# A change to a kernel

A Trainium2 kernel in raw Bass. Each change is traced through the code before it is run; then its result is given, and at the end why.

## The inputs

From the reference program:

~~~python
kernel_name = 'mk_gnn_resnorm_d4_gnn_r8_561e7b'
~~~

The reference program's inputs, by name, type and shape:

~~~text
x: float32 [12500, 16]
src: int32 [412500]
dst: int32 [412500]
edge_attr_16: float32 [412500, 16]
edge_type_8: int32 [412500]
L0_gnn_edge_emb: float32 [8, 256]
L0_gnn_w_ih: float32 [48, 16]
L0_gnn_w_hh: float32 [48, 16]
L0_gnn_b_ih: float32 [48]
L0_gnn_b_hh: float32 [48]
L1_gnn_We: float32 [16, 256]
L1_gnn_be: float32 [256]
L1_gnn_bias: float32 [16]
L2_gnn_W1: float32 [8, 16, 16]
L2_gnn_root1: float32 [16, 16]
L2_gnn_b1: float32 [16]
L2_gnn_W2: float32 [8, 16, 16]
L2_gnn_root2: float32 [16, 16]
L2_gnn_b2: float32 [16]
L3_gnn_W1: float32 [64, 32]
L3_gnn_b1: float32 [64]
L3_gnn_W2: float32 [16, 64]
L3_gnn_b2: float32 [16]
~~~

## The kernel

This version passes the check below. Parts that the changes do not touch are left out, as marked.

~~~python
from contextlib import ExitStack, contextmanager
import concourse.bass as bass
import concourse.mybir as mybir
import numpy as np
F32, I32, BF16 = mybir.dt.float32, mybir.dt.int32, mybir.dt.bfloat16
F16, F8, I16 = mybir.dt.float16, mybir.dt.float8e4, mybir.dt.int16
ALU = mybir.AluOpType
ACT = mybir.ActivationFunctionType
AX = mybir.AxisListType
P = 128
N_NODES = 12500
N_EDGES = 412500
# ... lines 13 to 24 left out
Q = 4
QUADS = -(-BLOCKS // Q)
C = 5
SPARE = 3
FIFTH = 3277
RING = 8
# ... lines 31 to 34 left out
NT = GROUPS + 1
# ... lines 36 to 64 left out
    sb = lambda name, shape, dt=F32: ctx.enter_context(nc.sbuf_tensor(name, shape, dt))
# ... lines 66 to 74 left out
    m.upper_b = sb("upper_b", [P, P], BF16)
    m.ones_b = sb("ones_b", [P, P], BF16)
# ... lines 77 to 87 left out
    m.last = sb("last", [1, BLOCKS], I32)
# ... lines 89 to 108 left out
    sb = lambda name, shape, dt=F32: ctx.enter_context(nc.sbuf_tensor(name, shape, dt))
# ... lines 110 to 127 left out
def load_and_constants(nc, m, e, a, tables, rec, spills):
    with ExitStack() as ctx:
        sb = lambda name, shape, dt=F32: ctx.enter_context(nc.sbuf_tensor(name, shape, dt))
# ... lines 131 to 147 left out
        span = sb("span", [BLOCKS, 8])
        span_i = sb("span_i", [BLOCKS, 4], I32)
        odd = sb("odd", [1, 2], I32)
        need = sb("need", [1, QUADS, Q])
# ... lines 152 to 163 left out
        rows_ready, cols_in_psum, cols_taken, w0_in_psum, ends_ready, ends_in_psum, span_ready, span_in_psum = (
            sem(n) for n in ("rows_ready", "cols_in_psum", "cols_taken", "w0_in_psum", "ends_ready", "ends_in_psum",
# ... lines 166 to 168 left out
        with nc.Block() as block:
            @block.sync
            def _(sp):
# ... lines 172 to 183 left out
                whole = (BLOCKS - 1) * P
                sp.dma_start(m.x[:, 0:BLOCKS - 1, 0:D],
                             a["x"][0:whole, :].rearrange("(b p) f -> p b f", p=P)).then_inc(x_in, 16)
                sp.dma_start(m.x[0:LAST_NODES, BLOCKS - 1, 0:D], a["x"][whole:N_NODES, :]).then_inc(x_in, 16)
# ... lines 188 to 191 left out
                for r in rec:
                    sp.dma_start(r[0:SLOTS, :].rearrange("(b p j) f -> p b (j f)", p=P, j=NT),
                                 wide_zero[:, :].unsqueeze(1).to_broadcast([P, QUADS, NT * RW])).then_inc(zeroed, 16)
                    n += 1
                for spill in spills:
                    w = spill.shape[1]
                    sp.dma_start(spill.rearrange("(b p) f -> p b f", p=P),
                                 wide_zero[:, 0:w].unsqueeze(1).to_broadcast([P, BLOCKS + 1, w])).then_inc(zeroed, 16)
# ... lines 200 to 202 left out
            def small_loads():
# ... lines 204 to 232 left out
                for p in range(3):
                    for side in range(2):
                        at = (3 * side + p) * (D + 1)
                        for n in range(2):
                            part = (n + side) % 2
# ... lines 238 to 280 left out
            def _(pe):
                pe.wait_ge(consts_made, 4)
                with pe.Fori(0, LOAD_GROUPS) as j:
                    pe.wait_ge(rows_ready, j + 1)
# ... lines 285 to 301 left out
            def _(dve):
                v = nc.vector
                count = [0]
                def link(ins):
                    count[0] += 1
                    ins.then_inc(dve_step, 1)
                    dve.wait_ge(dve_step, count[0])
# ... lines 309 to 322 left out
                with dve.Fori(0, LOAD_GROUPS) as j:
# ... lines 324 to 326 left out
                    last.then_inc(rows_ready, 1)
# ... lines 328 to 336 left out
                link(v.tensor_tensor(has2[:, :, :], per_tile(tmax), per_block(m.first), ALU.is_ge))
# ... lines 338 to 343 left out
                v.tensor_copy(m.w0a[:, 0:3 * D], ps_w[:, :])
                dve.wait_ge(ends_in_psum, 1)
                link(v.tensor_reduce(span[:, 0:2], ps_e[0:BLOCKS, :, :], AX.X, ALU.max))
                link(v.tensor_scalar(span[:, 2:3], span[:, 1:2], -1.0, T_BIG, ALU.mult, ALU.add))
                link(v.tensor_scalar(span[:, 2:3], span[:, 2:3], float(REAL_TILES - 1), None, ALU.min))
                link(v.tensor_scalar(span[:, 0:1], span[:, 0:1], float(REAL_TILES), None, ALU.min))
                link(v.tensor_tensor(span[:, 3:4], span[:, 0:1], span[:, 2:3], ALU.subtract))
# ... lines 351 to 360 stand in the diff
                v.tensor_copy(start_tile[:, :, :].rearrange("a n q -> a (n q)")[:, 0:BLOCKS], ps_s[0:1, 1, 0:BLOCKS])
                link(v.tensor_copy(need[:, :, :].rearrange("a n q -> a (n q)")[:, 0:BLOCKS], ps_s[0:1, 2, 0:BLOCKS]))
                v.memset(sofar[0][:, 0:1], 0.0)
                link(v.tensor_reduce(sofar[0][:, 1:QUADS + 1], need[:, :, :], AX.X, ALU.max))
                link(v.tensor_scalar(limit[:, :], sofar[0][:, 1:QUADS + 1], -float(C), float(TILES - C), ALU.mult, ALU.add))
                v.tensor_tensor(m.quad_tile0[:, :, :], start_tile[:, :, :],
                                limit[:, :].unsqueeze(2).to_broadcast([1, QUADS, Q]), ALU.min)
# ... lines 368 to 410 left out
                link(v.tensor_copy(m.upper_b[:, :], m.upper[:, :]))
                v.memset(m.ones_b[:, :], 1.0)
def sort_pass(nc, m, e, attr, rec, lines, stream, tail):
    with ExitStack() as ctx:
        sb = lambda n, shape, dt=F32: ctx.enter_context(nc.sbuf_tensor(f"sort_{n}", shape, dt))
        pb = lambda n, shape: ctx.enter_context(nc.psum_tensor(f"sort_{n}", shape, F32))
        sem = ctx.enter_context(stage_semaphores(nc, "sort"))
        ring = sb("ring", [P, RING, Q, C, RW])
        idx = sb("idx", [P, RING, Q, C], I32)
        keys = sb("keys", [P, RING, Q, C])
        key_bias = sb("key_bias", [P, QUADS, Q])
        hot_all = sb("hot", [P, 2, 2, Q // 2 * (C + 1) * NT], BF16)
        hots_of = hot_all.rearrange("p a w (q c g) -> p a w q c g", q=Q // 2, c=C + 1)
        row_first = sb("row_first", [P, QUADS])
# ... lines 425 to 435 stand in the diff
        recb = sb("recb", [P, 2, NT, RW])
        cols = sb("cols", [P, 2, 2, 3, NT], F16)
        square = sb("square", [P, 2, NT])
        cols_t = sb("cols_t", [3 * NT, 2, P], F16)
        rows = [sb(f"rows{h}", [3, NT, 2, P], F16) for h in range(2)]
        window = sb("window", [3, SPREAD + 1, P], F16)
# ... lines 442 to 452 left out
        hi1 = [ends_room[:, hi_at + h * SORT_SHARE * BLOCKS:hi_at + (h + 1) * SORT_SHARE * BLOCKS]
               .rearrange("p (t n) -> p t n", n=BLOCKS) for h in range(2)]
        HALF = Q // 2
        ps_count = pb("ps_count", [P, 2, 2, 512])
        ps_sums = ps_count[:, :, :, 0:HALF * (C + 1) * NT].rearrange("p a w (q c g) -> p a w q c g", q=HALF, c=C + 1)
        ps_before = ps_sums[:, :, :, :, 0:C, :]
# ... lines 459 to 479 stand in the diff
        landed = [m.dma_sem(f"sort_landed{k}") for k in range(2)]
# ... lines 481 to 487 stand in the diff
        SEL_T = SPREAD * ROW_GROUPS
        GROUPS_ALL = SEL_T + ROW_GROUPS
        MIDDLE = SPREAD * P // 2
        def quad_range(eng, n):
            i0 = eng.value_load(m.quad_steps[0:1, bass.ds(n, 1)], min_val=0, max_val=1 << 20)
            i1 = eng.value_load(m.quad_steps[0:1, bass.ds(n + 1, 1)], min_val=1, max_val=1 << 20)
            return i0, i1
# ... lines 495 to 497 left out
        def all_steps(eng):
            i0 = eng.value_load(m.quad_steps[0:1, QUADS:QUADS + 1], min_val=1, max_val=1 << 20)
            i1 = eng.value_load(m.quad_steps[0:1, QUADS + 1:QUADS + 2], min_val=RING, max_val=1 << 20)
            return i0, i1
# ... lines 502 to 505 left out
        def place_of(i):
            return bass.ds(i & (RING - 1), 1)
# ... lines 508 to 514 left out
        with nc.Block() as block:
            @block.sync
            def _(sp):
                edges = attr.rearrange("(t p) f -> p t f", p=P)
                def load_attrs(n):
                    i0, i1 = quad_range(sp, n)
                    t0 = first_tiles(sp, n)
                    with sp.Fori(i0, i1) as i:
                        sp.wait_ge(attr_in, i * (16 * Q))
                        sp.sem_inc(sp_passed, 1)
                        sp.wait_ge(scattered, i + 1)
                        sp.sem_inc(sp_passed, 1)
                        for q in range(Q):
                            sp.dma_start(ring[:, place_of(i), q, :, 0:D].squeeze(1),
                                         edges[:, tiles(t0[q] + local(i, i0) * C, C), :]).then_inc(attr_in, 16)
                def load_records(b, n, q):
                    sp.wait_ge(rec_in, b * 16)
                    sp.sem_inc(sp_passed, 1)
                    sp.wait_ge(built, b + 1)
                    sp.sem_inc(sp_passed, 1)
# ... lines 535 to 537 left out
                def lay_rows(b, h):
                    sp.wait_ge(cols_taken, b + 1)
                    sp.sem_inc(sp_passed, 1)
                    sp.wait_ge(rows_ready, b * GROUPS_ALL + GROUPS_ALL)
                    sp.sem_inc(sp_passed, 1)
                    sp.dma_start(lines[h].rearrange("r j w n -> (r j) w n"), cols_t[:, :, :]).then_inc(lines_out, 16)
                    sp.wait_ge(lines_out, b * 16 + 16)
                    sp.sem_inc(sp_passed, 1)
                    sp.dma_start(rows[h][0:3, :, :, :], lines[h]).then_inc(rows_in[h], 16)
                def store(b, h):
                    sp.wait_ge(built, b + 1 + 2)
                    sp.sem_inc(sp_passed, 1)
                    sp.wait_ge(rows_taken, b * GROUPS_ALL + GROUPS_ALL + 2)
                    sp.sem_inc(sp_passed, 1)
                    sp.wait_ge(stored, b * 32 + 64)
                    sp.sem_inc(sp_passed, 1)
                    sp.dma_start(stream[bass.ds(b, 1), :, :].squeeze(0), made[:, h, 0:ST_CODE // 2]).then_inc(stored, 16)
                    sp.dma_start(tail[bass.ds(b, 1), :, :].squeeze(0), made[:, h, ST_CODE // 2:]).then_inc(stored, 16)
                def move_blocks(n, blocks):
                    _, i1 = quad_range(sp, n)
                    sp.wait_ge(scattered, i1 + RING)
                    sp.sem_inc(sp_passed, 1)
# ... lines 560 to 574 left out
                i0, i1 = all_steps(sp)
                with sp.Fori(i0, i1) as i:
                    sp.wait_ge(attr_in, i * (16 * Q))
                    sp.sem_inc(sp_passed, 1)
                    sp.wait_ge(scattered, i + 1)
                    sp.sem_inc(sp_passed, 1)
                    for q in range(Q):
                        sp.dma_start(ring[:, place_of(i), q, :, 0:D].squeeze(1), edges[:, 0:C, :]).then_inc(attr_in, 16)
# ... lines 583 to 591 left out
            def _(pool):
                _, end = all_steps(pool)
                with pool.Fori(0, end, RING) as u:
                    for s in range(RING):
                        pool.wait_ge(fields_ready, u + s + 1)
                        pool.sem_inc(passed, 1)
                        pool.wait_ge(attr_in, u * (16 * Q) + (s + 1) * (16 * Q))
                        pool.sem_inc(passed, 1)
                        pool.wait_ge(idx_ready, u + s + 1)
                        pool.sem_inc(passed, 1)
                        for c in range(C):
                            at = s * C + c
                            pool.wait_ge(landed[at & 1], u * (16 * Q * C // 2) + (at >> 1) * (16 * Q))
                            if c == 1:
                                pool.sem_inc(scattered, 1)
                            else:
                                pool.sem_inc(passed, 1)
# ... lines 609 to 612 left out
                for k in range(2):
                    pool.wait_ge(landed[k], end * (16 * Q * C // 2))
                    pool.sem_inc(passed, 1)
                pool.sem_inc(scattered, 1)
            @block.scalar
            def _(act):
                act.sem_inc(scattered, RING - 1)
                act.wait_ge(ring_made, READY)
                def make_keys(n, i, tile, t0):
# ... lines 622 to 624 left out
                    last.then_inc(keys_ready, 1)
                def prepare(n):
                    i0, i1 = quad_range(act, n)
                    t0 = first_tiles(act, n)
                    act.wait_ge(scattered, i0 + 1)
                    if not isinstance(n, int):
                        act.wait_ge(hot_made, i0 + n)
                    make_keys(n, i0, 0, t0)
                    with act.Fori(i0, i1) as i:
                        for q in range(Q):
                            now = tiles(t0[q] + local(i, i0) * C, C)
                            last = nc.scalar.copy(ring[:, place_of(i), q, :, D + 1:D + 5].squeeze(1), e.fields[:, now, :])
                        last.then_inc(fields_ready, 1)
                        act.wait_ge(scattered, i + 2)
                        make_keys(n, i + 1, local(i + 1, i0) * C, t0)
                def pads():
                    i0, i1 = all_steps(act)
                    with act.Fori(i0, i1) as i:
                        act.wait_ge(scattered, i + 1)
                        nc.scalar.copy(ring[:, place_of(i), 0, :, D + 1:D + 5].squeeze(1), e.fields[:, 0:C, :]).then_inc(fields_ready, 1)
# ... lines 645 to 648 left out
                def take_rows(b, h):
                    act.wait_ge(stored, b * 32 + 32)
                    act.sem_inc(act_passed, 1)
                    now = hots(h)
                    by_window = now[:, 0:GROUPS * SPREAD * P].rearrange("p (j k n) -> p j k n", k=SPREAD, n=P)
                    for n in range(GROUPS_ALL):
                        w, first, count = tiles_of(n)
                        act.wait_ge(rows_ready, b * GROUPS_ALL + (n + 1 + 2 * GROUPS_ALL))
# ... lines 657 to 666 left out
                        nc.scalar.activation(out, row_bank(n)[:, 0:count, :], ACT.Relu, bias=window_bias[:, w:w + 1],
                                             saturate=False).then_inc(rows_taken, 1)
# ... lines 669 to 683 left out
            def _(pe):
                mm = nc.tensor.matmul
                def count(a):
                    now = bass.ds(a & 1, 1)
                    pe.wait_ge(hot_made, a + 1)
                    pe.wait_ge(taken, a + 1)
                    for w in range(2):
                        mm(ps_count[:, now, w, 0:HALF * (C + 1) * NT].squeeze(1), m.upper_b[:, :],
                           hot_all[:, now, w, :].squeeze(1), start=True, stop=False, skip_group_check=True)
                        for d in range(1, C + 1):
                            last = mm(ps_sums[:, now, w, :, d:C + 1, :].squeeze(1), m.ones_b[:, :],
                                      hots_of[:, now, w, :, 0:C + 1 - d, :].squeeze(1), start=False, stop=d == C,
                                      skip_group_check=True)
# ... lines 697 to 712 stand in the diff
                    pe.wait_ge(codes_made, b + 1)
                    pe.wait_ge(cols_taken, b)
                    for what in range(2):
                        last = mm(ps_cols[:, what, :], cols[:, h, what, :, :].rearrange("p r j -> p (r j)"), m.ident_h[:, :],
                                  start=True, stop=True, skip_group_check=True)
                    last.then_inc(cols_turned, 1)
                def spread(b, h, turns):
                    pe.wait_ge(rows_in[h], turns * 16 + 16)
                    pe.sem_inc(pe_passed, 1)
                    for n in range(GROUPS_ALL):
                        w, first, count = tiles_of(n)
                        what = int(w >= SPREAD)
                        pe.wait_ge(rows_taken, b * GROUPS_ALL + max(n - len(row_banks) + 3, 2))
# ... lines 726 to 729 left out
                        last.then_inc(rows_ready, 1)
# ... lines 731 to 740 left out
                pe.sem_inc(rows_ready, 2 * GROUPS_ALL)
# ... lines 742 to 753 left out
                        turn_cols(b + 1, (b + 1) & 1)
                    spread(b, b & 1, b >> 1)
                    count_sources(b, b & 1)
                mm(hist, m.zeros[:, 0:P], m.zeros[:, 0:BLOCKS], start=False, stop=True, skip_group_check=True)\
                    .then_inc(hist_done, 1)
            @block.vector
# ... lines 760 to 766 stand in the diff
                for c in range(C):
                    spare = SPARE - 1 if c == C - 1 else c & 1
                    for made_of in (trash, none):
                        v.tensor_scalar(made_of[:, :, c], m.trash_row[:, :].to_broadcast([P, Q]), float(spare * P), None,
                                        ALU.add).then_inc(ring_made, 1)
                v.tensor_scalar(row_first[:, :], m.first[:, 0:QUADS], float(NT), None, ALU.mult).then_inc(ring_made, 1)
                for q in range(Q):
                    v.tensor_scalar(key_bias[:, :, q], m.minus_first[:, 0:QUADS], 3.0 * NT, -float(q * P * NT), ALU.mult, ALU.add)\
                        .then_inc(ring_made, 1)
                laid = [0]
                def link(ins):
                    laid[0] += 1
                    ins.then_inc(line_made, 1)
                    dve.wait_ge(line_made, laid[0])
# ... lines 781 to 795 left out
                dve.sem_inc(counted, 2)
                dve.sem_inc(taken, 2)
                dve.sem_inc(rows_taken, 2)
                dve.sem_inc(built, 2)
                def find(i, n):
                    a = i + n
                    now = bass.ds(a & 1, 1)
                    dve.wait_ge(counted, a + 1)
                    dve.wait_ge(keys_ready, a + 1)
                    shape = [P, Q, C, NT]
                    v.tensor_tensor(hots_of[:, now, :, :, 0:C, :].squeeze(1).rearrange("p w q c g -> p (w q) c g"),
                                    keys[:, place_of(i), :, :].squeeze(1).unsqueeze(3).to_broadcast(shape),
                                    row[:, :].unsqueeze(1).unsqueeze(1).to_broadcast(shape), ALU.is_equal).then_inc(hot_made, 1)
# ... lines 809 to 814 stand in the diff
                        done[0] += 1
                        ins.then_inc(step, 1)
                        return done[0]
                    def need(number):
                        dve.wait_ge(step, number)
                    dve.wait_ge(counted, a + 3)
                    halves = lambda x: x.rearrange("p (w q) c g -> p w q c g", w=2)
                    for w in range(2):
                        n_before = made_one(v.tensor_tensor(
                            halves(before[:, :, :, :])[:, w, :, :, :], ps_before[:, now, w, :, :, :].squeeze(1),
                            base[:, w * HALF:(w + 1) * HALF, :].unsqueeze(2).to_broadcast([P, HALF, C, NT]), ALU.add))
                    n_off = made_one(v.tensor_scalar(off[:, :, :], my_keys, row[:, 0:1], None, ALU.subtract))
                    need(n_before)
                    v.tensor_tensor(base[:, :, :].rearrange("p (w q) g -> p w q g", w=2),
                                    base[:, :, :].rearrange("p (w q) g -> p w q g", w=2),
                                    ps_total[:, now, :, :, :].squeeze(1), ALU.add).then_inc(taken, 1)
                    n_mine = made_one(v.tensor_tensor(before[:, :, :, :], before[:, :, :, :],
                                                      hots_of[:, now, :, :, 0:C, :].squeeze(1)
                                                      .rearrange("p w q c g -> p (w q) c g"), ALU.mult))
                    need(n_off)
                    n_inside = made_one(v.tensor_scalar(inside[:, :, :], off[:, :, :], 0.0, None, ALU.is_ge))
                    need(n_mine)
                    n_rank = made_one(v.tensor_reduce(rank[:, :, :], before[:, :, :, :], AX.X, ALU.add))
                    need(n_inside)
# ... lines 839 to 868 stand in the diff
                    v.memset(base[:, :, :], 0.0)
                    v.tensor_scalar(row[:, :], m.iota[:, 0:NT], row_first[:, bass.ds(n, 1)], None, ALU.add)\
# ... lines 871 to 879 stand in the diff
                    dve.wait_ge(ends_summed, b + 1)
                    dve.sem_inc(dve_passed, 1)
                    for k, (out, w) in enumerate(((hi1, BLOCKS), (lo1, P))):
                        shape = [P, SORT_SHARE, w]
                        last = v.tensor_tensor(out[h], sources[:, h, k, :].unsqueeze(2).to_broadcast(shape),
                                               m.iota[:, 0:w].unsqueeze(1).to_broadcast(shape), ALU.is_equal, saturate=False)
                    last.then_inc(ends_made, 1)
                def columns(b, h):
# ... lines 888 to 890 left out
                    v.tensor_scalar(x[:, 0, :], recb[:, h, :, D + 1:D + 2].squeeze(2), -float(MIDDLE), None, ALU.add)
# ... lines 892 to 897 left out
                    v.tensor_tensor(cols[:, h, :, 1, :], square[:, :, :], cols[:, h, :, 0, :], ALU.subtract).then_inc(codes_made, 1)
                def build(b, h):
                    now = hots(h)
# ... lines 901 to 916 left out
                    dve.wait_ge(codes_made, b + 1)
                    dve.sem_inc(built, 1)
# ... lines 919 to 926 left out
                i0, i1 = all_steps(dve)
                with dve.Fori(i0, i1) as i:
                    dve.wait_ge(scattered, i + 1)
                    v.tensor_copy(idx[:, place_of(i), :, :].squeeze(1), none[:, :, :])\
                        .then_inc(idx_ready, 1)
# ... lines 932 to 956 left out
def spill_pass(nc, m, name, rec, table, sums, wide, by_attr):
    cols = wide * D + (0 if by_attr else TYPES)
    with ExitStack() as ctx:
        sb = lambda n, shape, dt=F32: ctx.enter_context(nc.sbuf_tensor(f"{name}_{n}", shape, dt))
# ... lines 961 to 969 left out
        place = sb("place", [P, 1])
# ... lines 971 to 974 left out
        src_ready, turned, same_made, outer_made, sums_ready, place_made, out_ready, step, passed = (
# ... lines 976 to 978 left out
        def count(eng):
            return [0] + [eng.value_load(m.spill[0:1, q:q + 1], min_val=1, max_val=TILES * Q) for q in range(1, Q + 1)]
        def total(eng):
            return eng.value_load(m.spill[0:1, Q:Q + 1], min_val=1, max_val=TILES * Q)
        with nc.Block() as block:
            @block.sync
            def _(sp):
                n = count(sp)
                for q in range(Q):
                    with sp.Fori(n[q], n[q + 1]) as i:
                        sp.wait_ge(out_ready, i + 1)
                        sp.sem_inc(passed, 1)
# ... lines 991 to 993 left out
            def _(pool):
                n = total(pool)
                with pool.Fori(0, n) as i:
                    pool.wait_ge(src_ready, i + 1)
                    pool.sem_inc(passed, 1)
# ... lines 999 to 1003 left out
                    pool.sem_inc(passed, 1)
# ... lines 1005 to 1028 left out
            def _(dve):
# ... lines 1030 to 1033 left out
                with dve.Fori(0, n) as i:
# ... lines 1035 to 1051 left out
                    v.tensor_tensor(place[:, :], recs[:, D + 2:D + 3], place[:, :], ALU.add).then_inc(place_made, 1)
                    dve.wait_ge(landed, i * 16 + 16)
                    kinds = recs[:, 0:AW] if by_attr else outer[:, cols - TYPES:cols]
                    v.tensor_tensor(outer[:, 0:wide * D].rearrange("p (w f) -> p w f", f=D),
                                    kinds.unsqueeze(2).to_broadcast([P, wide, D]),
                                    xg[:, :].unsqueeze(1).to_broadcast([P, wide, D]), ALU.mult).then_inc(outer_made, 1)
def kind_pass(nc, m, name, stream, spilled, layer, by_count=None, count=False, weights=(), width=D):
# ... lines 1059 to 1061 left out
    with ExitStack() as ctx:
        sb = lambda n, shape, dt=F32: ctx.enter_context(nc.sbuf_tensor(f"{name}_{n}", shape, dt))
# ... lines 1064 to 1084 left out
        (gathered, taken, expanded, added, finished, own_made, own_turned, turned_out, multiplied,
         step, passed, rows_ready, pe_passed, dve_passed, act_passed) = (
            sem(n) for n in ("gathered", "taken", "expanded", "added", "finished", "own_made", "own_turned", "turned_out",
# ... lines 1088 to 1091 left out
        with nc.Block() as block:
            @block.sync
            def _(sp):
# ... lines 1095 to 1105 left out
                def next_block(b, b2, h):
                    for q in range(BATCHES):
                        sp.wait_ge(gathered, b * BATCHES + q + 1)
                        sp.sem_inc(passed, 1)
                        load_hot(b2, q)
                        sp.wait_ge(expanded, b * BATCHES + q + 3)
                        sp.sem_inc(passed, 1)
                        load_kind(b2, q)
                        sp.wait_ge(added, b * BATCHES + q + 3)
                        sp.sem_inc(passed, 1)
# ... lines 1116 to 1137 left out
            def _(pe):
                mm = nc.tensor.matmul
                def gather(b, q, h):
                    now = hots(hot[q])
# ... lines 1142 to 1155 left out
                def scatter(b, q, h):
                    now = hots(sel[q])
# ... lines 1158 to 1167 left out
                def turn(b):
# ... lines 1169 to 1277 left out
def attr_pass(nc, m, name, stream, rec, spilled, weights):
# ... lines 1279 to 1281 left out
    with ExitStack() as ctx:
        sb = lambda n, shape, dt=F32: ctx.enter_context(nc.sbuf_tensor(f"{name}_{n}", shape, dt))
# ... lines 1284 to 1295 left out
        away = sb("away", [P, share, BLOCKS + P], BF16)
# ... lines 1297 to 1313 left out
        with nc.Block() as block:
# ... lines 1315 to 1338 left out
            def _(pool):
                g = nc.gpsimd
                with nc.Fori(0, BLOCKS, 2, engines=[pool.engine], hint_back_edge=True) as pair:
                    b = nc.s_assert_within(pair, 0, BLOCKS - 2, skip_runtime_bounds_check_because=EVEN)
                    for h in range(2):
                        now = bass.ds((b + h) * share + first_tile, share)
# ... lines 1345 to 1348 left out
            def _(pe):
                mm = nc.tensor.matmul
                def histogram(b, h):
                    pe.wait_ge(hist_made, b + 3)
                    for n in range(share):
                        last = mm(hist[:, :], ends1[h][:, n, BLOCKS:], ends1[h][:, n, 0:BLOCKS], start=False, stop=False,
                                  skip_group_check=True)
                    last.then_inc(hist_summed, 1)
                def gather(b, q, h):
                    now = hots(h)
# ... lines 1359 to 1380 left out
                def turn(b):
# ... lines 1382 to 1412 left out
                mm(hist[:, :], m.zeros[:, 0:P], m.zeros[:, 0:BLOCKS], start=False, stop=True,
                   skip_group_check=True).then_inc(multiplied, 1)
# ... lines 1415 to 1494 left out
        step = sem("step")
# ... lines 1496 to 1510 left out
def node_pass(nc, m, name, body, table_out=None):
    with ExitStack() as ctx:
        sb = lambda n, shape, dt=F32: ctx.enter_context(nc.sbuf_tensor(f"{name}_{n}", shape, dt))
# ... lines 1514 to 1516 left out
        step, to_act, from_act, x_ready = (sem(n) for n in ("step", "to_act", "from_act", "x_ready"))
        x_out = m.dma_sem(f"{name}_x_out")
        asked = []
        with nc.Block() as block:
            @block.vector
            def _(dve):
                v = nc.vector
                count = [0]
                def link(ins):
                    count[0] += 1
                    ins.then_inc(step, 1)
                    dve.wait_ge(step, count[0])
# ... lines 1529 to 1556 left out
def relu_pass(nc, m, table_out):
    h_ready, h_out = m.dma_sem("h_ready"), m.dma_sem("h_out")
    with nc.sbuf_tensor("h_keep", [P, BLOCKS, D], F32) as keep, nc.Block() as block:
# ... lines 1560 to 1573 left out
        step, to_act, from_act = (sem(n) for n in ("step", "to_act", "from_act"))
# ... lines 1575 to 1599 left out
def spill_sheaf_pass(nc, m, rec, table, sums):
    with ExitStack() as ctx:
        sb = lambda n, shape, dt=F32: ctx.enter_context(nc.sbuf_tensor(f"x4_{n}", shape, dt))
# ... lines 1603 to 1606 left out
        idx = sb("idx", [P, 2], I32)
# ... lines 1608 to 1619 left out
        part = sb("part", [P, 2, D])
# ... lines 1621 to 1623 left out
        place = sb("place", [P, 2])
# ... lines 1625 to 1631 left out
        ones_made, ids_ready, idx_ready, turned, x_ready, hid_in_psum, hid_ready, v_ready, same_made, msg_made, sums_ready, \
            place_made, out_ready, step, passed = (
# ... lines 1634 to 1636 left out
        LINKS = 17
        def total(eng):
            return eng.value_load(m.spill[0:1, Q:Q + 1], min_val=1, max_val=TILES * Q)
        with nc.Block() as block:
# ... lines 1641 to 1668 left out
            def _(pe):
                mm, tr = nc.tensor.matmul, nc.tensor.transpose
# ... lines 1671 to 1704 left out
            def _(dve):
# ... lines 1706 to 1709 left out
                with nc.Fori(0, n, engines=[dve.engine], hint_back_edge=True) as i:
                    done = [0]
                    def link(ins):
                        done[0] += 1
                        ins.then_inc(step, 1)
                        dve.wait_ge(step, i * LINKS + done[0])
# ... lines 1716 to 1754 left out
def slot_sheaf_pass(nc, m, stream, tail):
    K3 = 3 * (D + 1)
    BT = 8
    NB = NT // BT
    SUB = 4
    NS = NT // SUB
    SET = (0, 1, 2, 0, 1)
    with ExitStack() as ctx:
        sb = lambda n, shape, dt=F32: ctx.enter_context(nc.sbuf_tensor(f"sheaf_{n}", shape, dt))
# ... lines 1764 to 1792 left out
        part = sb("part", [P, BT, 2, D])
# ... lines 1794 to 1812 left out
        LINKS = 10
# ... lines 1814 to 1820 left out
        with nc.Block() as block:
# ... lines 1822 to 1935 left out
            def _(pe):
                mm = nc.tensor.matmul
                def turn(s_all, s):
                    q, first = s >> 1, (s & 1) * SUB
                    now, own_side = hots(gather[q]), side[s // (NS // 2)]
# ... lines 1941 to 1967 left out
                def reflect(s_all, s, n):
                    pe.wait_ge(hid_ready, s_all + 1)
                    if not s & 1:
                        pe.wait_ge(v_taken, n)
                        mm(ps_v, m.ones_b[0:3, :], bias8[0:3, :, :].rearrange("p k c -> p (k c)"), start=True, stop=False,
                           skip_group_check=True)
                    for c in range(SUB):
                        at = ((s & 1) * SUB + c) * 2 * D
                        last = mm(ps_v[:, at:at + 2 * D], hid[s & 1][:, c * P:(c + 1) * P], m.w3v[:, :], start=False, stop=True,
                                  skip_group_check=True)
                    last.then_inc(hid_read, 1)
                def scatter(n, q, b):
                    now = hots(sel[q])
                    pe.wait_ge(split_ready, n + 1)
                    pe.wait_ge(hot_ready, n + 1)
                    if q == 0:
                        pe.wait_ge(finished, b + 1)
                        mm(acc_bank[:, 0:6 * D], m.zeros[:, 0:P], m.zeros[:, 0:6 * D], start=True, stop=False,
                           skip_group_check=True)
                    pe.sem_inc(pe_passed, 1)
                    parts, now_t = msg3[SET[q]], hot_t[SET[q]]
                    for c in range(BT):
                        j = q * BT + c
                        mm(acc, now[:, c * P:(c + 1) * P], parts[:, :, c, 0, :], start=False, stop=False,
                           skip_group_check=True)
# ... lines 1993 to 2001 left out
                def all_sums(start):
                    for n, bank in enumerate(by_src + [acc_bank]):
                        for c in range(2):
                            last = mm(bank[:, c * 256:(c + 1) * 256], m.zeros[:, 0:P], m.zeros[:, 0:256], start=start, stop=not start,
                                      skip_group_check=True)
# ... lines 2007 to 2042 left out
            def _(dve):
                v = nc.vector
                made = [0]
                def link(ins):
                    made[0] += 1
                    ins.then_inc(parts_made, 1)
                    dve.wait_ge(parts_made, made[0])
# ... lines 2050 to 2097 left out
                def compute(n, k):
                    done = [0]
# ... lines 2100 to 2103 left out
                    def need(number):
                        dve.wait_ge(step, n * LINKS + number + 3)
# ... lines 2106 to 2159 left out
def last_nodes(nc, m, sums, out):
    with ExitStack() as ctx:
        part = [ctx.enter_context(nc.sbuf_tensor(f"part{k}", [P, BLOCKS, D], F32)) for k in range(2)]
# ... lines 2163 to 2180 left out
        with nc.Block() as block:
            @block.sync
            def _(sp):
                whole = (BLOCKS - 1) * P
# ... lines 2185 to 2283 left out
~~~

## The check

Each version is built for the chip and then run in the instruction-level simulator with its race detector on. The run must end, and the outputs must be finite and agree with the reference within bounds. A version can fail by a data race, a semaphore race, a deadlock, NaN or inf, wrong values, a read of memory that it has not written, or a refusal by the build. The simulator fills memory that was never written with NaN and refuses most reads of bytes that still belong to an earlier tile.

## Change 1, to the kernel above

~~~diff
--- before.py
+++ after.py
@@ -351,10 +351,10 @@
                 link(v.tensor_scalar(span_i[:, 0:1], span[:, 3:4], float(G - 1), 1.0, ALU.add, ALU.max))
                 link(v.tensor_scalar(span_i[:, 1:2], span_i[:, 0:1], G.bit_length() - 1, None, ALU.arith_shift_right))
                 v.tensor_scalar(span[:, 4:5], span_i[:, 1:2], 2.0, None, ALU.max)
-                link(v.tensor_scalar(span_i[:, 2:3], span[:, 3:4], float(C - 1), float(C), ALU.add, ALU.max))
+                link(v.tensor_scalar(span_i[:, 2:3], span[:, 3:4], float(C - 1), 2.0 * C, ALU.add, ALU.max))
                 link(v.tensor_scalar(span_i[:, 2:3], span_i[:, 2:3], FIFTH, None, ALU.mult))
                 link(v.tensor_scalar(span_i[:, 2:3], span_i[:, 2:3], 14, None, ALU.arith_shift_right))
-                v.memset(need[:, :, :], 1.0)
+                v.memset(need[:, :, :], 2.0)
                 v.memset(start_tile[:, :, :], 0.0)
                 v.tensor_copy(span[:, 5:6], span_i[:, 2:3]).then_inc(span_ready, 1)
                 dve.wait_ge(span_in_psum, 1)
@@ -425,11 +425,11 @@
         row = sb("row", [P, NT])
         base = sb("base", [P, Q, NT])
         before = sb("before", [P, Q, C, NT])
-        rank, off, inside, here, slot, away, part, whole, over = (
-            sb(n, [P, Q, C]) for n in ("rank", "off", "inside", "here", "slot", "away", "part", "whole", "over"))
-        late_wide = sb("late", [P, Q * (C + 1)], BF16)
-        late_of = late_wide.rearrange("p (q c) -> p q c", q=Q)
-        late = late_of[:, :, 0:C]
+        rank, off, inside, here, away, part, over = (
+            sb(n, [P, Q, C]) for n in ("rank", "off", "inside", "here", "away", "part", "over"))
+        slots, wholes = (sb(n, [P, 2, Q, C]) for n in ("slots", "wholes"))
+        late_wide = sb("late", [P, 2, Q * (C + 1)], BF16)
+        late_of = late_wide.rearrange("p h (q c) -> p h q c", q=Q)
         late_base = sb("late_base", [P, Q])
         none = sb("none", [P, Q, C], I32)
         trash = sb("trash", [P, Q, C])
@@ -459,21 +459,20 @@
         ps_total = ps_sums[:, :, :, :, C, :]
         ps_late_all = pb("ps_late", [P, 512])
         ps_cols = ps_late_all[0:3 * NT, P:3 * P].rearrange("p (w n) -> p w n", w=2)
-        ps_late_sums = ps_late_all[:, 0:Q * (C + 1)].rearrange("p (q c) -> p q c", q=Q)
-        ps_late = ps_late_sums[:, :, 0:C]
-        ps_late_total = ps_late_sums[:, :, C]
+        ps_late_wide = ps_late_all[:, 0:2 * Q * (C + 1)].rearrange("p (h n) -> p h n", h=2)
+        ps_late_sums = ps_late_wide.rearrange("p h (q c) -> p h q c", q=Q)
         ps_rows = pb("ps_rows", [P, 2, 4, P])
         ps_hist = pb("ps_hist", [P, 512])
         hist = ps_hist[:, 0:BLOCKS]
         row_banks = [ps_rows.rearrange("p w k n -> p (w k) n")]
         row_banks += [ps_count[:, a, :, :].rearrange("p w (k n) -> p (w k) n", n=P) for a in range(2)]
-        (keys_ready, fields_ready, idx_ready, scattered, hot_made, counted, taken, late_made, late_counted, step,
+        (keys_ready, fields_ready, idx_ready, scattered, hot_made, counted, taken, late_made, late_counted, step, late_step,
          rows_ready, rows_taken, codes_made, built, passed, sp_passed, base_made, ring_made, spill_made,
          dve_passed, pe_passed, act_passed, x_made, squares_made, kinds_made, cols_turned, cols_taken, line_made,
          sources_taken, ends_made, ends_summed, hist_done) = (
             sem(n) for n in (
                 "keys_ready", "fields_ready", "idx_ready", "scattered", "hot_made", "counted", "taken", "late_made",
-                "late_counted", "step", "rows_ready", "rows_taken", "codes_made", "built", "passed", "sp_passed",
+                "late_counted", "step", "late_step", "rows_ready", "rows_taken", "codes_made", "built", "passed", "sp_passed",
                 "base_made", "ring_made", "spill_made", "dve_passed", "pe_passed",
                 "act_passed", "x_made", "squares_made", "kinds_made", "cols_turned", "cols_taken", "line_made",
                 "sources_taken", "ends_made", "ends_summed", "hist_done"))
@@ -481,7 +480,8 @@
         attr_in, rec_in, lines_out, stored, wiped = (
             m.dma_sem(f"sort_{n}") for n in ("attr_in", "rec_in", "lines_out", "stored", "wiped"))
         rows_in = [m.dma_sem(f"sort_rows_in{h}") for h in range(2)]
-        LINKS = 14
+        LINKS = 11
+        LATE_LINKS = 3
         READY = 5 + 2 * C + Q
         WIDE = 8
         ROW_GROUPS = NT // WIDE
@@ -697,16 +697,20 @@
                     last.then_inc(counted, 1)
                 def count_late(i):
                     pe.wait_ge(late_made, i + 1)
-                    mm(ps_late_all[:, 0:Q * (C + 1)], m.upper_b[:, :], late_wide[:, :], start=True, stop=False, skip_group_check=True)
+                    now = bass.ds(i & 1, 1)
+                    mm(ps_late_wide[:, now, :].squeeze(1), m.upper_b[:, :], late_wide[:, now, :].squeeze(1), start=True, stop=False,
+                       skip_group_check=True)
                     for d in range(1, C + 1):
-                        last = mm(ps_late_sums[:, :, d:C + 1], m.ones_b[:, :], late_of[:, :, 0:C + 1 - d], start=False,
-                                  stop=d == C, skip_group_check=True)
+                        last = mm(ps_late_sums[:, now, :, d:C + 1].squeeze(1), m.ones_b[:, :],
+                                  late_of[:, now, :, 0:C + 1 - d].squeeze(1), start=False, stop=d == C, skip_group_check=True)
                     last.then_inc(late_counted, 1)
                 def one_quad(n, b):
                     i0, i1 = quad_range(pe, n)
                     pe.wait_ge(rows_taken, b * GROUPS_ALL + 2)
                     count(i0 + n)
-                    with pe.Fori(i0, i1) as i:
+                    count(i0 + n + 1)
+                    count_late(i0)
+                    with pe.Fori(i0 + 1, i1) as i:
                         count(i + n + 1)
                         count_late(i)
                 def turn_cols(b, h):
@@ -760,7 +764,7 @@
             def _(dve):
                 v = nc.vector
                 v.memset(hot_all[:, :, :, :], 0.0)
-                v.memset(late_wide[:, :], 0.0)
+                v.memset(late_wide[:, :, :], 0.0)
                 v.memset(ring[:, :, :, :, :], 1.0).then_inc(ring_made, 1)
                 v.memset(late_base[:, :], float(SLOTS)).then_inc(ring_made, 1)
                 v.memset(zero_rec[:, :], 0.0).then_inc(ring_made, 1)
@@ -809,6 +813,8 @@
                 def place(i, n):
                     a = i + n
                     now = bass.ds(a & 1, 1)
+                    turn = bass.ds(i & 1, 1)
+                    late, slot, whole = late_of[:, turn, :, 0:C].squeeze(1), slots[:, turn, :, :].squeeze(1), wholes[:, turn, :, :].squeeze(1)
                     my_keys = keys[:, place_of(i), :, :].squeeze(1)
                     done = [0]
                     def made_one(ins):
@@ -839,30 +845,33 @@
                     n_here = made_one(v.scalar_tensor_tensor(here[:, :, :], off[:, :, :], float(NT), inside[:, :, :],
                                                              ALU.is_lt, ALU.mult))
                     need(n_rank)
-                    v.tensor_scalar(late[:, :, :], rank[:, :, :], float(P), None, ALU.is_ge).then_inc(late_made, 1)
-                    n_slot = made_one(v.scalar_tensor_tensor(slot[:, :, :], rank[:, :, :], float(NT), my_keys, ALU.mult, ALU.add))
+                    v.tensor_scalar(late, rank[:, :, :], float(P), None, ALU.is_ge).then_inc(late_made, 1)
+                    n_slot = made_one(v.scalar_tensor_tensor(slot, rank[:, :, :], float(NT), my_keys, ALU.mult, ALU.add))
                     need(n_slot)
                     need(n_here)
-                    n_away = made_one(v.tensor_tensor(away[:, :, :], slot[:, :, :], trash[:, :, :], ALU.subtract))
+                    n_away = made_one(v.tensor_tensor(away[:, :, :], slot, trash[:, :, :], ALU.subtract))
                     need(n_away)
                     n_part = made_one(v.tensor_tensor(part[:, :, :], away[:, :, :], here[:, :, :], ALU.mult))
                     need(n_part)
-                    n_whole = made_one(v.tensor_tensor(whole[:, :, :], part[:, :, :], trash[:, :, :], ALU.add))
+                    n_whole = made_one(v.tensor_tensor(whole, part[:, :, :], trash[:, :, :], ALU.add))
+                    need(n_whole)
+                    dve.sem_inc(step, -LINKS)
+                    assert done[0] == LINKS, done
+                def place_late(i):
+                    turn = bass.ds(i & 1, 1)
+                    late, slot, whole = late_of[:, turn, :, 0:C].squeeze(1), slots[:, turn, :, :].squeeze(1), wholes[:, turn, :, :].squeeze(1)
                     dve.wait_ge(late_counted, i + 1)
-                    n_over = made_one(v.tensor_tensor(over[:, :, :], ps_late,
-                                                      late_base[:, :].unsqueeze(2).to_broadcast([P, Q, C]), ALU.add))
-                    need(n_over)
-                    n_over = made_one(v.tensor_tensor(over[:, :, :], over[:, :, :], slot[:, :, :], ALU.subtract))
-                    v.tensor_tensor(late_base[:, :], late_base[:, :], ps_late_total, ALU.add)
-                    need(n_over)
-                    n_over = made_one(v.tensor_tensor(over[:, :, :], over[:, :, :], late[:, :, :], ALU.mult))
-                    need(n_over)
-                    need(n_whole)
+                    v.tensor_tensor(over[:, :, :], ps_late_sums[:, turn, :, 0:C].squeeze(1),
+                                    late_base[:, :].unsqueeze(2).to_broadcast([P, Q, C]), ALU.add).then_inc(late_step, 1)
+                    dve.wait_ge(late_step, 1)
+                    v.tensor_tensor(over[:, :, :], over[:, :, :], slot, ALU.subtract).then_inc(late_step, 1)
+                    v.tensor_tensor(late_base[:, :], late_base[:, :], ps_late_sums[:, turn, :, C].squeeze(1), ALU.add)
+                    dve.wait_ge(late_step, 2)
+                    v.tensor_tensor(over[:, :, :], over[:, :, :], late, ALU.mult).then_inc(late_step, 1)
+                    dve.wait_ge(late_step, LATE_LINKS)
                     dve.wait_ge(scattered, i + 1)
-                    dve.sem_inc(step, -LINKS)
-                    v.tensor_tensor(idx[:, place_of(i), :, :].squeeze(1), whole[:, :, :], over[:, :, :], ALU.add)\
-                        .then_inc(idx_ready, 1)
-                    assert done[0] == LINKS, done
+                    dve.sem_inc(late_step, -LATE_LINKS)
+                    v.tensor_tensor(idx[:, place_of(i), :, :].squeeze(1), whole, over[:, :, :], ALU.add).then_inc(idx_ready, 1)
                 def one_quad(n):
                     i0, i1 = quad_range(dve, n)
                     dve.wait_ge(idx_ready, i0)
@@ -871,9 +880,13 @@
                         .then_inc(base_made, 1)
                     dve.wait_ge(base_made, n + 1)
                     find(i0, n)
-                    with dve.Fori(i0, i1) as i:
+                    find(i0 + 1, n)
+                    place(i0, n)
+                    with dve.Fori(i0 + 1, i1) as i:
                         find(i + 1, n)
                         place(i, n)
+                        place_late(i - 1)
+                    place_late(i1 - 1)
                     dve.sem_inc(taken, 1)
                 def split_sources(b, h):
                     dve.wait_ge(sources_taken, b + 1)
~~~

### Trace

1. The hunks, in order.
- Hunk 1: the floor on `span_i[:, 2:3]` goes from `C` to `2.0 * C`; the memset of `need` goes from 1.0 to 2.0. Both feed the step count per quad.
- Hunk 2: `slot`, `whole` and `late_wide` get two halves (`slots`, `wholes`, `late_of[p h q c]`).
- Hunk 3: `ps_late_wide` takes columns 0:48 of `ps_late_all` as two halves of 24; new semaphore `late_step`.
- Hunk 4: `LINKS` 14 to 11, `LATE_LINKS = 3`.
- Hunk 5: PE `count_late` writes half `i & 1`; PE `one_quad` peels its first trip.
- Hunk 6: the memset of `late_wide` takes three dims.
- Hunks 7 and 8: `place` uses half `turn`; its tail becomes `place_late`.
- Hunk 9: DVE `one_quad` peels the first `find` and `place`, and runs `place_late(i - 1)` one step behind.

2. Step count. `max(x + 4, 10) * 3277 >> 14`: 10 gives 32770 >> 14 = 2; 14 gives 45878 >> 14 = 2; 15 gives 49155 >> 14 = 3. Padding of `need` is 2.0. So `i1 - i0 >= 2` and `Fori(i0 + 1, i1)` has at least one trip. `limit` is `TILES - C * steps`, so the start tile follows the larger count. Lines 368 to 410, which form `quad_steps`, are left out.

3. Link counts. `place` calls `made_one` twice for `n_before`, then `n_off`, `n_mine`, `n_inside`, `n_rank`, `n_here`, `n_slot`, `n_away`, `n_part`, `n_whole`: 11, equal to `LINKS`. `need(n_whole)` waits for 11 before the `-LINKS`. `place_late` increments `late_step` three times and waits for 3 before `-LATE_LINKS`. Both counts return to 0.

4. Progress. `count(a)` waits `taken >= a + 1`, with 2 given at the start; `place` waits `counted >= a + 3`. PE order: `count(a0)`, `count(a0 + 1)`, `count_late(i0)`, `count(a0 + 2)`, `count_late(i0 + 1)`. DVE order: `find(i0)`, `find(i0 + 1)`, `place(i0)`, `find(i0 + 2)`, `place(i0 + 1)`, `place_late(i0)`. `place_late(i0)` needs `late_counted >= i0 + 1`, which needs only `place(i0)`. `find(i + 1)` needs `keys_ready`, which ACT raises after `scattered >= i + 2`; `scattered` starts at 7 and rises after the pool sees `idx_ready`. A lag of one step fits within that lead. The closing `place_late(i1 - 1)` brings `idx_ready` to `i1`, which the next quad waits for. No cycle forms.

5. SBUF halves. `place(i)` writes `late` half `i & 1`; PE read that half in `count_late(i - 2)`. `place_late(i - 2)` precedes `place(i)` on DVE and holds `dve.wait_ge(late_counted, i - 1)`, which orders the write after the PE read. `slot` and `whole` of half `i & 1` are read in `place_late(i - 2)` and rewritten in `place(i)`, on one engine with many semaphore waits between. Column `C` of both halves is zeroed by the memset of hunk 6.

6. `over`. The last instruction of `place_late(i - 1)` reads it; the next write is a read-then-write pair on DVE, with `find` and `place` between in the loop. After the last trip, `place_late(i1 - 1)` directly follows `place_late(i1 - 2)`: a write after a read on the DVE queue, which the Trainium skill ("PSUM — Partial Sum Buffer") calls strict FIFO. `late_base` is updated, and read again after the waits `late_step >= 2` and `>= 3` on a later instruction. That chain stands.

7. PSUM geometry. `ps_late_all` is `[P, 512]` fp32, 2 KiB per partition, one bank. `Q * (C + 1) = 24` columns, so half 0 is columns 0:24 (bytes 0 to 95) and half 1 is columns 24:48 (bytes 96 to 191). Both lie in the same bank over all 128 partitions; `ps_cols` at columns 128:384 does not overlap them. By contrast `ps_count` is `[P, 2, 2, 512]`, a separate bank for each half.

8. Does `start=True` on one half damage the other? It clears written-bits over the bank but not data. The group of the other half was complete, since PE runs `count_late(i - 1)` to its `stop` first. The values survive for a later read.

9. Can PE write one half while DVE reads the other? Before the change, `count_late(i)` waited on `late_made >= i + 1`, raised in `place(i)`, after the reads of `ps_late` in `place(i - 1)`; the reads of step `i` waited on `late_counted >= i + 1`. PE and DVE alternated in the bank.

10. After the change, take quad 0, `i0 = 0`, trip `i = 1`. `place(1)` runs `v.tensor_scalar(late, rank, ...).then_inc(late_made, 1)`, so `late_made = 2`. PE has already finished `count(2)` or needs only `hot_made >= 3` and `taken >= 3`, both met by `find(2)` and `place(0)`. It passes `pe.wait_ge(late_made, 2)` and issues six matmuls into columns 24:48. DVE finishes `place(1)` and enters `place_late(0)`. Its only guard is `dve.wait_ge(late_counted, 1)`, met since `count_late(0)`. It reads `ps_late_sums[:, 0, :, 0:C]` and then `ps_late_sums[:, 0, :, C]`, columns 0:24 of the same bank.

11. Is there any edge between those accesses? DVE does not wait for `late_counted >= 2` until `place_late(1)`. `count_late(1)` waits for nothing that `place_late(0)` raises: `late_step` is seen by DVE only, and `idx_ready` by the pool and DVE. The PE write and the DVE read are unordered. A middle trip, `i = 5`, pairs `count_late(5)` on half 1 with `place_late(4)` on half 0; the last trip pairs `count_late(i1 - 1)` with `place_late(i1 - 2)`. Step 2 guarantees one such trip in every quad.

12. The Trainium skill ("PSUM — Partial Sum Buffer") states that a TensorE write and a VectorE read on one bank and quadrant collide even at disjoint columns, that the hardware does not arbitrate, and that PSUM has to be guarded by bank, not by address. Both accesses span all four quadrants. This is a bank conflict with no ordering semaphore.

13. Same addresses. `count_late(i + 2)` rewrites half `i & 1` after `late_made >= i + 3`, raised in `place(i + 2)`, which follows `place_late(i)` on DVE. The address-level reuse is ordered; only the bank-level pair is open.

14. Remaining places. New operands are DVE reads with at most one PSUM input each and matmul outputs of at most 24 fp32 columns with register offsets, all element aligned. SBUF growth is a few hundred bytes, PSUM growth none, and one semaphore is added.

15. Weighing. Counts, progress and the reuse of the SBUF halves close. An open fault is the unordered PE write and DVE read in the single bank of `ps_late_all`, present on the first loop trip of quad 0 whatever the timing. The remaining doubt is whether the detector judges PSUM by bank; the check names bank conflicts among data races. The forecast is a data race between `count_late(1)` and `place_late(0)`.

Verdict before the run: it fails with a data race (chance of passing: 17 in 100).

### Result

The version failed with a data race.

~~~text
PsumBankConflict: PSUM bank conflict (core 0): DVE READ(sort_ps_late) and the earlier PE WRITE(sort_ps_late) both use PSUM bank 4, partitions 0-31, and nothing orders them: the earlier instruction is PE instruction #133 and engine DVE is only synchronized with PE instructions through #115.
Prior Instruction I-3487 :  PE Matmult out=[dt.float32@sort_ps_late_set:R[PE_tmp_3485][[512, 128], [6, 4]]] in=[dt.bfloat16@sort_late_set:R[PE_tmp_3446][[48, 128], [6, 4]], dt.bfloat16@ones_b_set:[[128, 128], [1, 128]]] start_tensor_calc=False stop_tensor_calc=True tile_size=(128, 128) tile_position=(0, 0)  update:S[sort_late_counted]++1
Current Instruction I-4905 : DVE TensorTensor out=[dt.float32@sort_over_set:[[20, 128], [1, 20]]] in=[dt.float32@sort_ps_late_set:R[DVE_tmp_4914][[512, 128], [6, 4], [1, 5]], dt.float32@sort_late_base_set:[[4, 128], [1, 4], [0, 5]]] op=AluOpType.add  update:S[sort_late_step]++1
~~~

## Trying a fix

Steps 10 to 12 found this fault: the DVE read of `sort_ps_late` in bank 4 belongs to `place_late(i - 1)`, and PE #133 is the last matmul of `count_late(i)`, beyond #115. The read has to precede the `late_made` increment in `place(i)`; all eight banks are allocated.

~~~diff
--- before.py
+++ after.py
@@ -885,6 +885,6 @@
                     with dve.Fori(i0 + 1, i1) as i:
                         find(i + 1, n)
+                        place_late(i - 1)
                         place(i, n)
-                        place_late(i - 1)
                     place_late(i1 - 1)
                     dve.sem_inc(taken, 1)
~~~

`place_late(i - 1)` still runs one trip behind, after `find(i + 1)`, but its bank reads now precede the `late_made` increment that releases `count_late(i)`. Its own wait needs only `count_late(i - 1)`, released by the previous `place`, so no cycle forms. Link counts, halves and semaphore totals stay the same. The remaining risk is a fault later in the run, likely around the raised step floor or the left-out block code, which the early race could have hidden. Chance of passing: 86 in 100.

The patched version passed the check.

The run confirms that reading before `late_made` rises closes the conflict; the patched version was not run on a chip. The patch cures the fault. It gives up the overlap of `count_late(i - 1)` with `place(i)` and leaves the doubled SBUF and PSUM halves without need. "has to precede" is too strong: a wait for the later `late_counted` would order the read too. "Its own wait needs only" leaves out the other wait of `place_late`: for the call `place_late(i - 1)` it asks for `scattered >= i`.

## Why change 1 failed

The rule is the one the Trainium skill ("PSUM — Partial Sum Buffer") states: two engines on one bank and quadrant collide even at disjoint columns, so PSUM is guarded by bank. In the kernel before the change the reads waited for the `count_late` of their own step, and the next `late_made` came after them. A chip could be harmed too: nothing keeps the two accesses apart in time, and by that page such an overlap raises `PSUM_COLLISION` and mostly gives the reader wrong data (not run).

The trace in hindsight. The forecast was right. Step 10 decided it, on the one-bank geometry of step 7. Step 10 calls `dve.wait_ge(late_counted, 1)` the "only guard"; that holds for the first read, while the read of column `C` also follows `dve.wait_ge(late_step, 1)`, which orders nothing against PE. Step 7 gives each half of `ps_count` one bank; by its shape `[P, 2, 2, 512]` each half has two, and the contrast still holds. Step 6 takes the last two `place_late` calls of a quad to follow each other directly; that spacing is gone in the patched version, where `place` stands between them, and the pass does not test it. Step 2 gives `limit` as `TILES - C * steps`; the printed line multiplies by `-float(C)` and adds `float(TILES - C)`, which is `TILES - C * (steps + 1)`. That still follows the larger count and does not bear on the fault. Steps 2 and 11 rest on the left-out lines that form `quad_steps`. Step 15 says that the check names bank conflicts among data races; the printed check names a data race but no bank conflict. The result settles the doubt there: the detector judges PSUM by bank. The trip that step 10 names is likely, not printed.

To carry over. When a change lets a PSUM reader lag one step behind the matmuls and double-buffers by columns, check whether the halves share a bank and a quadrant; if they do, each read needs a semaphore order against the writes to the other half too.
